# A change to a kernel

A Trainium2 kernel in raw Bass. Each change is traced through the code before it is run; then its result is given, and at the end why.

## The inputs

From the reference program:

~~~python
kernel_name = 'mk_adaln_ffn_d1_seqx_r8_42eab4'
~~~

The reference program's inputs, by name, type and shape:

~~~text
x: float32 [64, 32, 512]
cond_128: float32 [64, 128]
L0_cond_W0: float32 [128, 128]
L0_cond_b0: float32 [128]
L0_cond_W1: float32 [128, 128]
L0_cond_b1: float32 [128]
L0_cond_W2: float32 [128, 8]
L0_cond_b2: float32 [8]
L0_cond_weight: float32 [8, 32, 32, 1]
L0_cond_bias_k: float32 [8, 32]
L0_ffn_gate_w: float32 [512, 8]
L0_ffn_up_w: float32 [512, 1024]
L0_ffn_down_w: float32 [1024, 512]
L0_ffn_fc1_w: float32 [512, 256]
L0_ffn_fc2_w: float32 [256, 512]
L0_ffn_expert_w: float32 [256, 256]
L0_ffn_ln_gamma: float32 [512]
L0_ffn_ln_beta: float32 [512]
~~~

## The kernel

This version passes the check below. Parts that the changes do not touch are left out, as marked.

~~~python
import concourse.bass as bass
from concourse import mybir
from contextlib import ExitStack
def adaln_ffn_kernel(
    nc: bass.Bass,
    x: bass.AP,
    mlp: bass.AP,
    kernels: bass.AP,
    latents: bass.AP,
    experts: bass.AP,
    up_w: bass.AP,
    down_w: bass.AP,
    affine: bass.AP,
    out: bass.AP,
):
    fp32 = mybir.dt.float32
    f32r = mybir.dt.float32r
    ALU = mybir.AluOpType
    ACT = mybir.ActivationFunctionType
    AX = mybir.AxisListType
    NB, C, HID = x.shape
    D = mlp.shape[0]
    K = mlp.shape[1] - NB - 2 * D - 2
    LO, K2 = slice(0, K), 2 * K
    ONE_BITS = 0x3F800000
    INT = up_w.shape[1]
    LAT = experts.shape[0]
    NE = latents.shape[1] - LAT
    P = 128
    G = P // C
    NT = NB // G
    TB = 4
    TOK = TB * P
    NBLK = NT // TB
    HC, IC, LC = HID // P, INT // P, LAT // P
    FIRST, REST = slice(0, LAT + HID // 2), slice(LAT + HID // 2, LAT + HID)
    EPS = 1e-5
    WB = 4
    UP_COLS = [(0, 1), (1, 1), (2, 2), (4, 2), (6, 2)]
    DNC = IC // 4
    UP_BANK = [m % WB for m in range(IC)]
    LAT_BANK = [0, 1]
    GATE_BANK = 2
    MIX_BANK = [3, 5, 7, 0]
    MIX0_BANK = [5, 4, 5, 4]
    x_v = x.rearrange("(n g) c h -> (g c) n h", g=G)
    out_v = out.rearrange("(n g) c h -> (g c) n h", g=G)
    up_v = up_w.rearrange("(k p) n -> p k n", p=P)
# ... lines 49 to 52 left out
    aggb_dram = nc.dram_tensor("aggb_dram", (NB * C,), fp32).ap()
    ctx = ExitStack()
    with ctx:
        def sb(name, shape, dt=fp32):
            return ctx.enter_context(nc.sbuf_tensor(name, shape, dt))
        def sem(name):
            return ctx.enter_context(nc.semaphore(name))
# ... lines 60 to 67 left out
        h_hi = sb("h_hi", [P, HC, TOK], f32r)
        h_lo = sb("h_lo", [P, HC, TOK], f32r)
# ... lines 70 to 73 left out
        x_cur = sb("x_cur", [P, TB, HID])
# ... lines 75 to 88 left out
        agg = sb("agg", [P, NT, C])
        mix = sb("mix", [P, TB, P])
# ... lines 91 to 100 left out
        mlp_sb = sb("mlp_sb", [D, mlp.shape[1]])
# ... lines 102 to 111 left out
        weight_T = sb("weight_T", [P, C, K])
# ... lines 113 to 121 left out
        att_P = sb("att_P", [P, NT, K])
# ... lines 123 to 127 left out
        first_terms = relu_sq[:, :, :].rearrange("p a (t o k) -> p (a t) o k", o=C, k=K)
        next_terms = y_buf[:, :, :].rearrange("p a (t o k) -> p (a t) o k", o=C, k=K)
        bias_rows = sq_lo[:, 0, :]
        bias_parts = bias_rows[0:K2, :]
# ... lines 132 to 134 left out
        att_bias = y_buf[0:K2, 0, 0:TOK]
        aggb_rows = sb("aggb_rows", [NB, C])
        h_sum = [h_full[:, 0, :], h_full[:, 1, :], experts_sb[:, 0, 0:TOK], experts_sb[:, 1, 0:TOK]]
# ... lines 138 to 141 left out
        ones = sq_lo[:, 1, 0:P]
        half = sb("half", [P, 1])
        warm = sb("warm", [P, 1])
        ps = ctx.enter_context(nc.psum_tensor("ps", [P, 8, TOK], fp32))
        H1 = ps[:, 4, 0:2 * NB].rearrange("p (a b) -> p a b", a=2)
        H2 = ps[:, 4, 2 * NB:4 * NB].rearrange("p (a b) -> p a b", a=2)
        LOGIT = ps[0:NB, 2, 0:K]
        ATT_T = ps[0:K2, 4, 256:256 + NB]
        ATT_P = ps[:, 3, 0:NT * K].rearrange("p (t k) -> p t k", k=K)
        WEIGHT_T = ps[:, 5, 0:K * C]
        IDLE = ps[:, 0, 0:2 * P].rearrange("p (a n) -> p a n", a=2)
        GATE = ps[:, GATE_BANK, 0:P].rearrange("p (t r) -> p t r", t=TB)
        AGGB_ROWS = ps[0:NB, 2, 0:C]
        Q = [ps[:, 6, :], ps[:, 7, :]]
        SPREAD = ps[:, 3, 0:P]
        LAST = slice((TB - 1) * P, TB * P)
        lat_scaled = relu_sq[:, :, 0:P]
        def shared(t):
            return ps[:, 4 + t % 2, :]
        def routed(t):
            return ps[:, 6 + t % 2, :]
        def last_shared(half):
            return [shared(TB - 1), ps[:, LAT_BANK[0], :]][half][:, 0:HID // 2]
        mlp_loaded = [sem(f"mlp_loaded{i}") for i in range(2)]
        weight_loaded = sem("weight_loaded")
        bias_loaded = sem("bias_loaded")
        experts_loaded = [sem(f"experts_loaded{i}") for i in range(2)]
        b2_loaded = sem("b2_loaded")
        x_loaded = sem("x_loaded")
        first_x_loaded = sem("first_x_loaded")
# ... lines 172 to 177 left out
        const_ready = sem("const_ready")
        dve_const = sem("dve_const")
# ... lines 180 to 191 left out
        sel_ready = sem("sel_ready")
        weight_t_ready = sem("weight_t_ready")
        repeat_ready = sem("repeat_ready")
        padded = sem("padded")
# ... lines 196 to 200 left out
        attP_copied = sem("attP_copied")
        first_terms_ready = sem("first_terms_ready")
        first_agg_ready = sem("first_agg_ready")
        next_terms_ready = sem("next_terms_ready")
        next_agg_ready = sem("next_agg_ready")
        q_done = sem("q_done")
        q_hi_ready = sem("q_hi_ready")
        q_lo_ready = sem("q_lo_ready")
        attb_ready = sem("attb_ready")
        attb_hi_ready = [sem(f"attb_hi_ready{i}") for i in range(2)]
        attb_lo_ready = sem("attb_lo_ready")
        rows_done = sem("rows_done")
        rows_copied = sem("rows_copied")
        rows_stored = sem("rows_stored")
        aggb_loaded = sem("aggb_loaded")
        mix0_act = sem("mix0_act")
        mix0_dve = sem("mix0_dve")
        up_hi_ready = sem("up_hi_ready")
        up_lo_ready = sem("up_lo_ready")
        fc1_hi_ready = sem("fc1_hi_ready")
# ... lines 221 to 224 left out
        mix_done = sem("mix_done")
        h_ready = sem("h_ready")
        h_kept = sem("h_kept")
        h_hi_ready = sem("h_hi_ready")
        h_lo_ready = sem("h_lo_ready")
        up_done = sem("up_done")
        relu_done = sem("relu_done")
# ... lines 232 to 258 left out
        def wait_past(eng, semaphore, value):
            if not (isinstance(value, int) and value == 0):
                eng.wait_ge(semaphore, value)
        block = ctx.enter_context(nc.Block())
        @block.sync
        def _(sp):
            sp.dma_start(mlp_sb[:, 0:NB + D], mlp[:, 0:NB + D]).then_inc(mlp_loaded[0], 16)
            sp.dma_start(mlp_sb[:, NB + D:], mlp[:, NB + D:]).then_inc(mlp_loaded[1], 16)
            sp.dma_start(b2_rows[:, :], kernels[0, C * C + C:C * C + C + K].partition_broadcast(NB)
                         ).then_inc(b2_loaded, 16)
            sp.dma_start(experts_sb[:, :, FIRST], experts_v[:, :, FIRST]).then_inc(experts_loaded[0], 16)
            sp.dma_start(experts_sb[:, :, REST], experts_v[:, :, REST]).then_inc(experts_loaded[1], 16)
            def load_up(i):
                m, n = UP_COLS[i]
                cols = slice(m * P, (m + n) * P)
                sp.dma_start(up_raw[:, :, cols], up_v[:, :, cols]).then_inc(up_loaded[i], 16)
            load_up(0)
            sp.dma_start(x_cur[:, 0:2, :], x_v[:, 0:2, :]).then_inc(first_x_loaded, 16)
            sp.dma_start(x_cur[:, 2:TB, :], x_v[:, 2:TB, :]).then_inc(x_loaded, 16)
            for i in range(1, len(UP_COLS)):
                load_up(i)
            sp.wait_ge(rows_copied, 1)
            sp.dma_start(aggb_dram.rearrange("(b o) -> b o", o=C), aggb_rows[:, :]).then_inc(rows_stored, 16)
            sp.dma_start(latents_sb[:, :, :], latents_v).then_inc(latents_loaded, 16)
            sp.dma_start(affine_sb[:, :, :], affine.partition_broadcast(P)).then_inc(affine_loaded, 16)
            sp.wait_ge(rows_stored, 16)
            sp.dma_start(agg_b[:, TOK:], aggb_dram[TOK:].partition_broadcast(P)).then_inc(aggb_loaded, 16)
            sp.wait_ge(up_hi_ready, IC)
            sp.wait_ge(up_lo_ready, IC)
            for i in range(4):
                sp.dma_start(down_raw[:, i * DNC:(i + 1) * DNC, :],
                             down_v[:, i * DNC:(i + 1) * DNC, :]).then_inc(down_loaded[i], 16)
            def load_next_x(b):
                sp.wait_ge(mix_done, HC * (b + 1))
                sp.wait_ge(xbeta_ready, b + 1)
                sp.dma_start(x_cur[:, :, :], x_v[:, bass.ds((b + 1) * TB, TB), :]).then_inc(x_loaded, 16)
            def store_block(b, tiles=TB):
                for t in range(tiles):
                    sp.wait_ge(final_done, TB * b + t + 1)
                    sp.dma_start(out_v[:, bass.ds(b * TB + t, 1), :],
                                 out_buf[:, t:t + 1, :]).then_inc(stored[t], 16)
            with sp.Fori(0, NBLK - 1) as b:
                load_next_x(b)
                store_block(b)
            store_block(NBLK - 1, TB - 1)
            for half in (0, 1):
                cols = slice(half * HID // 2, (half + 1) * HID // 2)
                sp.wait_ge(final_done, NT + half)
                sp.dma_start(out_v[:, NT - 1:NT, cols], out_buf[:, TB - 1:TB, cols]).then_inc(stored[TB - 1], 16)
            for t in range(TB - 1):
                sp.wait_ge(stored[t], 16 * NBLK)
            sp.wait_ge(stored[TB - 1], 16 * (NBLK + 1))
        @block.gpsimd
        def _(pool):
            nc.gpsimd.memset(ident[:, :], 0.0).then_inc(zeroed, 1)
            pool.wait_ge(zeroed, 1)
            nc.gpsimd.affine_select(out=ident[:, :], in_=ident[:, :], compare_op=ALU.not_equal, fill=1.0,
                                    base=0, pattern=[[-1, P]], channel_multiplier=1).then_inc(const_ready, 1)
            nc.gpsimd.memset(mix[:, :, :], 0.0).then_inc(const_ready, 1)
            nc.gpsimd.memset(half[:, :], -0.5).then_inc(const_ready, 1)
            nc.gpsimd.memset(bias_rows.bitcast(mybir.dt.uint32), 0).then_inc(const_ready, 1)
            pool.wait_ge(bias_loaded, 16)
            pool.wait_ge(attT_copied, 1)
            for part in (0, 1):
                cols = slice(part * TOK // 2, (part + 1) * TOK // 2)
                seqs = slice(part * TOK // C // 2, (part + 1) * TOK // C // 2)
                nc.gpsimd.tensor_tensor(
                    att_bias[:, cols].rearrange("k (b o) -> k b o", o=C),
                    att_T[:, seqs].unsqueeze(2).to_broadcast([K2, TOK // C // 2, C]),
                    bias_raw.unsqueeze(1).to_broadcast([K2, TOK // C // 2, C]),
                    ALU.mult).then_inc(attb_ready, 1)
            second = slice(TOK // 2, TOK)
            pool.wait_ge(attb_ready, 2)
            nc.gpsimd.tensor_copy(bias_parts[:, second], att_bias[:, second]).then_inc(attb_hi_ready[1], 1)
            for part in (0, 1):
                cols = slice(part * TOK // 2, (part + 1) * TOK // 2)
                pool.wait_ge(attb_hi_ready[part], 1)
                nc.gpsimd.tensor_tensor(bias_parts[LO, cols], att_bias[LO, cols], bias_parts[LO, cols].bitcast(fp32),
                                        ALU.subtract).then_inc(attb_lo_ready, 1)
            pool.wait_ge(fc1_hi_ready, 1)
            nc.gpsimd.tensor_tensor(fc1_lo[:, :, :], fc1_raw, fc1_hi[:, :, :].bitcast(fp32),
                                    ALU.subtract).then_inc(fc1_lo_ready, 1)
            def next_mix(b):
                pool.wait_ge(mix_done, HC * (b + 1))
                pool.wait_ge(xbeta_ready, b + 1)
                pool.wait_ge(next_agg_ready, b + 1)
                for g in range(G):
                    if g > 0:
                        pool.wait_ge(mix_ready, G * b + g)
                    r = slice(g * C, (g + 1) * C)
                    nc.gpsimd.tensor_copy(mix[r, :, r], agg[r, bass.ds((b + 1) * TB, TB), :]).then_inc(mix_ready, 1)
            def x_plus_beta(b):
                pool.wait_ge(x_loaded, 16 * (b + 1))
                wait_past(pool, final_done, TB * b)
                nc.gpsimd.tensor_tensor(x_beta, x_cur[:, :, :],
                                        beta_b.unsqueeze(1).to_broadcast([P, TB, HID]),
                                        ALU.add).then_inc(xbeta_ready, 1)
            def inverse_deviations(b):
                for t in range(TB):
                    pool.wait_ge(mv_done, 2 * (TB * b + t + 1))
                    nc.gpsimd.tensor_tensor(rstd[:, :], mv[:, 1:2], half[:, :], ALU.pow).then_inc(rstd_done, 1)
            pool.wait_ge(affine_loaded, 16)
            pool.wait_ge(first_x_loaded, 16)
            pool.wait_ge(down_hi_ready, 2)
            pool.wait_ge(down_lo_ready, 2)
            def pool_block(b):
                x_plus_beta(b)
                next_mix(b)
                pool.wait_ge(mix_ready, G * (b + 1))
                inverse_deviations(b)
            pool_block(0)
# ... lines 370 to 373 left out
        @block.scalar
        def _(act):
            act.dma_start(weight_raw[:, :, :], weight_v).then_inc(weight_loaded, 16)
            act.dma_start(bias_sb[:, :], kernels[0:K2, C * C:]).then_inc(bias_loaded, 16)
            act.wait_ge(dve_const, 2)
            nc.scalar.activation(warm[:, :], warm[:, :], ACT.Gelu).then_inc(warmed, 1)
            act.wait_ge(mlp_loaded[1], 16)
            act.wait_ge(h1_done, 1)
            nc.scalar.activation(hid1[:, :], H1[:, 0, :], ACT.Gelu, bias=b0_sb).then_inc(gelu_done, 1)
# ... lines 383 to 393 left out
            act.wait_ge(attT_done, 1)
            nc.scalar.copy(att_T[:, :], ATT_T).then_inc(attT_copied, 1)
            def split_up(i):
                m, n = UP_COLS[i]
                cols = slice(m * P, (m + n) * P)
                act.wait_ge(up_loaded[i], 16)
                nc.scalar.copy(up_hi[:, :, cols], up_raw[:, :, cols]).then_inc(up_hi_ready, n)
            def q_high(lc):
                act.wait_ge(q_done, lc + 1)
                nc.scalar.copy(q_hi[:, lc, :], Q[lc]).then_inc(q_hi_ready, 1)
            def mix_high(b):
                for c in range(HC):
                    act.wait_ge(h_ready, HC * (b - 1) + c + 1)
                    nc.scalar.copy(h_hi[:, c, :], h_sum[c]).then_inc(h_hi_ready, 1)
            def first_mix_high(c):
                act.wait_ge(mix_done, c + 1)
                nc.scalar.copy(h_hi[:, c, :], ps[:, MIX0_BANK[c], :]).then_inc(h_hi_ready, 1)
            def keep_first_mix(c):
                act.wait_ge(h_lo_ready, c + 1)
                nc.scalar.copy(h_sum[c], ps[:, MIX0_BANK[c], :]).then_inc(h_kept, 1)
            split_up(0)
            first = slice(0, TOK // 2)
            act.wait_ge(const_ready, 4)
            act.wait_ge(attb_ready, 1)
            nc.scalar.copy(bias_parts[:, first], att_bias[:, first]).then_inc(attb_hi_ready[0], 1)
            act.wait_ge(first_agg_ready, 1)
            for g in range(G):
                r = slice(g * C, (g + 1) * C)
                nc.scalar.copy(mix[r, 0:2, r], agg[r, 0:2, :]).then_inc(mix0_act, 1)
            act.wait_ge(first_agg_ready, 2)
            for g in (0, 1):
                r = slice(g * C, (g + 1) * C)
                nc.scalar.copy(mix[r, 2:TB, r], agg[r, 2:TB, :]).then_inc(mix0_act, 1)
            act.wait_ge(rows_done, 1)
            nc.scalar.copy(aggb_rows[:, :], AGGB_ROWS).then_inc(rows_copied, 1)
            split_up(1)
            first_mix_high(0)
            act.wait_ge(first_terms_ready, 2)
            nc.scalar.copy(att_P[:, :, :], ATT_P).then_inc(attP_copied, 1)
            split_up(2)
            first_mix_high(1)
            keep_first_mix(0)
            split_up(3)
            keep_first_mix(1)
            split_up(4)
            first_mix_high(2)
            first_mix_high(3)
            act.wait_ge(q_done, LC)
            keep_first_mix(2)
            keep_first_mix(3)
            act.wait_ge(latents_loaded, 16)
            nc.scalar.copy(fc1_hi[:, :, :], fc1_raw).then_inc(fc1_hi_ready, 1)
            def relu_square(b, m):
                act.wait_ge(up_done, IC * b + m + 1)
                wait_past(act, sq_lo_ready, IC * b + max(m - 1, 0))
                nc.scalar.activation(relu_sq[:, m % 2, :], ps[:, UP_BANK[m], :], ACT.Relu).then_inc(relu_done, 1)
                act.wait_ge(relu_done, IC * b + m + 1)
                nc.scalar.activation(relu_sq[:, m % 2, :], relu_sq[:, m % 2, :], ACT.Square).then_inc(square_done, 1)
            def latent_gate(b):
                for lc in range(LC):
                    act.wait_ge(lat_done, LC * b + lc + 1)
                    nc.scalar.copy(lat_hi[:, lc, :], ps[:, LAT_BANK[lc], :]).then_inc(lat_hi_ready, 1)
                act.wait_ge(gate_done, G * (b + 1))
                nc.scalar.copy(gate_rows[:, :, :], GATE).then_inc(gate_copied, 1)
            def scale_routed(b, tiles=TB):
                act.wait_ge(top2_done, b + 1)
                for t in range(tiles):
                    act.wait_ge(routed_done, TB * b + t + 1)
                    wait_past(act, final_done, TB * b + max(t - 1, 0))
                    nc.scalar.mul(y_buf[:, t % 2, :], routed(t), top2[:, t:t + 1]).then_inc(scaled_done, 1)
            def down_high(i):
                ks = slice(i * DNC, (i + 1) * DNC)
                act.wait_ge(down_loaded[i], 16)
                nc.scalar.copy(down_hi[:, ks, :], down_raw[:, ks, :]).then_inc(down_hi_ready, 1)
# ... lines 468 to 493 left out
        def _(dve):
# ... lines 495 to 515 left out
            dve.wait_ge(b2_loaded, 16)
            nc.vector.tensor_tensor(logit_sb[:, :], LOGIT, b2_rows[:, :], ALU.add).then_inc(logit_ready, 1)
            dve.wait_ge(logit_ready, 1)
            nc.vector.tensor_reduce(neg_max[:, :], logit_sb[:, :], AX.X, ALU.max, negate=True).then_inc(max_done, 1)
            dve.wait_ge(exp_done, 1)
            nc.vector.reciprocal(exp_inv[:, :], exp_sum[:, :]).then_inc(inv_done, 1)
            dve.wait_ge(inv_done, 1)
            dve.wait_ge(sel_g_ready, 2)
            nc.vector.scalar_tensor_tensor(
                out=att_tiles[0:NB, :, :], in0=att_exp[:, :].unsqueeze(1).to_broadcast([NB, NT, K]),
                scalar=exp_inv[:, 0:1], in1=in_tile[:, :].unsqueeze(2).to_broadcast([NB, NT, K]),
                op0=ALU.mult, op1=ALU.mult).then_inc(att_tiles_ready, 1)
            dve.wait_ge(weightT_done, 1)
            nc.vector.tensor_copy(weight_T[:, :, :], WEIGHT_T.rearrange("p (k o) -> p o k", o=C)
                                  ).then_inc(weightT_copied, 1)
            dve.wait_ge(weightT_copied, 1)
            dve.wait_ge(attP_done, 1)
            for pair in (0, 1):
                ts = slice(2 * pair, 2 * pair + 2)
                nc.vector.tensor_tensor(
                    first_terms[:, ts, :, :], weight_T[:, :, :].unsqueeze(1).to_broadcast([P, 2, C, K]),
                    ATT_P[:, ts, :].unsqueeze(2).to_broadcast([P, 2, C, K]), ALU.mult).then_inc(first_terms_ready, 1)
                dve.wait_ge(first_terms_ready, pair + 1)
                nc.vector.tensor_reduce(agg[:, ts, :], first_terms[:, ts, :, :], AX.X, ALU.add
                                        ).then_inc(first_agg_ready, 1)
            def split_up(m, n=1):
                cols = slice(m * P, (m + n) * P)
                dve.wait_ge(up_hi_ready, m + n)
                nc.vector.tensor_tensor(up_lo[:, :, cols], up_raw[:, :, cols],
                                        up_hi[:, :, cols].bitcast(fp32), ALU.subtract).then_inc(up_lo_ready, n)
            def q_low(lc):
                dve.wait_ge(q_hi_ready, lc + 1)
                nc.vector.tensor_tensor(q_lo[:, lc, :], Q[lc], q_hi[:, lc, :].bitcast(fp32),
                                        ALU.subtract).then_inc(q_lo_ready, 1)
            def mix_bias(b, c):
                dve.wait_ge(mix_done, HC * b + c + 1)
                nc.vector.tensor_tensor(h_sum[c], ps[:, MIX_BANK[c], :],
                                        agg_b[:, bass.ds(b * TOK, TOK)], ALU.add).then_inc(h_ready, 1)
            def first_mix_low(c):
                dve.wait_ge(h_hi_ready, c + 1)
                nc.vector.tensor_tensor(h_lo[:, c, :], ps[:, MIX0_BANK[c], :], h_hi[:, c, :].bitcast(fp32),
                                        ALU.subtract).then_inc(h_lo_ready, 1)
            def spread_aggregate(b):
                if isinstance(b, int) and b == 0:
                    dve.wait_ge(attP_copied, 1)
                    dve.wait_ge(mix0_act, 6)
                else:
                    dve.wait_ge(mix_ready, G * b)
                nc.vector.tensor_tensor(
                    next_terms, weight_T[:, :, :].unsqueeze(1).to_broadcast([P, TB, C, K]),
                    att_P[:, bass.ds((b + 1) * TB, TB), :].unsqueeze(2).to_broadcast([P, TB, C, K]),
                    ALU.mult).then_inc(next_terms_ready, 1)
            def sum_aggregate(b):
                dve.wait_ge(next_terms_ready, b + 1)
                nc.vector.tensor_reduce(agg[:, bass.ds((b + 1) * TB, TB), :], next_terms, AX.X, ALU.add).then_inc(next_agg_ready, 1)
            def mix_low(b, c):
                dve.wait_ge(h_hi_ready, HC * b + c + 1)
                nc.vector.tensor_tensor(h_lo[:, c, :], h_sum[c], h_hi[:, c, :].bitcast(fp32),
                                        ALU.subtract).then_inc(h_lo_ready, 1)
            dve.wait_ge(const_ready, 2)
            dve.wait_ge(first_agg_ready, 2)
            for g in (2, 3):
                r = slice(g * C, (g + 1) * C)
                nc.vector.tensor_copy(mix[r, 2:TB, r], agg[r, 2:TB, :]).then_inc(mix0_dve, 1)
            split_up(0)
            split_up(1)
            first_mix_low(0)
            split_up(2)
            split_up(3)
            first_mix_low(1)
            split_up(4, 2)
            split_up(6, 2)
            first_mix_low(2)
            first_mix_low(3)
            def split_square(b, m):
                dve.wait_ge(square_done, IC * b + m + 1)
                nc.vector.tensor_copy(sq_hi[:, m, :], relu_sq[:, m % 2, :]).then_inc(sq_hi_ready, 1)
                dve.wait_ge(sq_hi_ready, IC * b + m + 1)
                nc.vector.tensor_tensor(sq_lo[:, m, :], relu_sq[:, m % 2, :], sq_hi[:, m, :].bitcast(fp32),
                                        ALU.subtract).then_inc(sq_lo_ready, 1)
            def latent_low(b):
                for lc in range(LC):
                    dve.wait_ge(lat_hi_ready, LC * b + lc + 1)
                    nc.vector.tensor_tensor(lat_lo[:, lc, :], ps[:, LAT_BANK[lc], :],
                                            lat_hi[:, lc, :].bitcast(fp32), ALU.subtract).then_inc(lat_lo_ready, 1)
            def top_two(b):
                dve.wait_ge(gate_copied, b + 1)
                nc.vector.transpose(logits[:, :, :].rearrange("p t e -> p (t e)"),
                                    gate_rows[:, :, :].rearrange("p t r -> p (t r)")).then_inc(gate_turned, 1)
                dve.wait_ge(latents_loaded, 16)
                dve.wait_ge(gate_turned, b + 1)
                for t in range(TB):
                    nc.vector.max(out=top8[:, t, :], in_=logits[:, t, 0:NE]).then_inc(top8_done, 1)
                dve.wait_ge(top8_done, TB * (b + 1))
                nc.vector.tensor_tensor(top2[:, :], top8[:, :, 0], top8[:, :, 1], ALU.add).then_inc(top2_done, 1)
# ... lines 611 to 660 left out
            def down_low(i):
                ks = slice(i * DNC, (i + 1) * DNC)
                dve.wait_ge(down_hi_ready, i + 1)
                nc.vector.tensor_tensor(down_lo[:, ks, :], down_raw[:, ks, :], down_hi[:, ks, :].bitcast(fp32),
                                        ALU.subtract).then_inc(down_lo_ready, 1)
# ... lines 666 to 721 left out
        def _(pe):
            def stay_warm(n):
                for i in range(n):
                    nc.tensor.matmul(IDLE, idle[:, :], idle[:, :].unsqueeze(1).to_broadcast([P, 2, P]),
                                     start=True, stop=True)
            def fold_expert(lc, half, m):
                cols = slice(half * HID // 2, (half + 1) * HID // 2)
                return nc.tensor.matmul(Q[lc][:, cols], expert_T[:, m, lc * P:(lc + 1) * P],
                                        fc2_raw[:, m, cols], start=(m == 0), stop=(m == LC - 1))
            pe.wait_ge(dve_const, 1)
            stay_warm(9)
            pe.wait_ge(mlp_loaded[0], 16)
            nc.tensor.matmul(H1, w0_sb, cond_T.unsqueeze(1).to_broadcast([D, 2, NB]),
                             start=True, stop=True).then_inc(h1_done, 1)
            stay_warm(2)
            pe.wait_ge(mlp_loaded[1], 16)
            pe.wait_ge(gelu_done, 1)
            nc.tensor.matmul(H2, w1_sb, hid1[:, :].unsqueeze(1).to_broadcast([D, 2, NB]),
                             start=True, stop=True).then_inc(h2_done, 1)
            stay_warm(2)
            pe.wait_ge(gelu_done, 2)
            nc.tensor.matmul(LOGIT, hid2[:, :], w2_sb, start=True, stop=True).then_inc(logit_done, 1)
            pe.wait_ge(weight_t_ready, 1)
            pe.wait_ge(repeat_ready, 1)
            nc.tensor.matmul(WEIGHT_T, repeat[:, :, :].rearrange("j g i -> j (g i)"), weight_pad,
                             start=True, stop=True).then_inc(weightT_done, 1)
            pe.wait_ge(experts_loaded[0], 16)
            fold_expert(0, 0, 0)
            pe.wait_ge(sel_ready, 1)
            pe.wait_ge(padded, 4)
            pe.wait_ge(att_tiles_ready, 1)
            nc.tensor.matmul(ATT_P.rearrange("p t k -> p (t k)"), sel[:, :, :].rearrange("b g i -> b (g i)"),
                             att_tiles[:, :, :].rearrange("b t k -> b (t k)"),
                             start=True, stop=True).then_inc(attP_done, 1)
            pe.wait_ge(const_ready, 1)
            pe.wait_ge(att_done, 1)
            nc.tensor.transpose(ATT_T, att[:, :, :].rearrange("b a k -> b (a k)"),
                                ident[0:NB, 0:NB]).then_inc(attT_done, 1)
            fold_expert(0, 0, 1)
            pe.wait_ge(bias_loaded, 16)
            pe.wait_ge(attT_copied, 1)
            nc.tensor.matmul(AGGB_ROWS, att_T[0:K, :], bias_raw[0:K, :], start=True, stop=True).then_inc(rows_done, 1)
            fold_expert(1, 0, 0)
            fold_expert(1, 0, 1)
            pe.wait_ge(experts_loaded[1], 16)
            fold_expert(0, 1, 0)
            fold_expert(0, 1, 1).then_inc(q_done, 1)
            def mix_chunk(b, c, bank):
                for t in range(TB):
                    last = nc.tensor.matmul(ps[:, bank, t * P:(t + 1) * P],
                                            x_cur[:, t, c * P:(c + 1) * P], mix[:, t, :], start=True, stop=True)
                last.then_inc(mix_done, 1)
            def first_mix_tiles(c, tiles):
                for t in tiles:
                    nc.tensor.matmul(ps[:, MIX0_BANK[c], t * P:(t + 1) * P], x_cur[:, t, c * P:(c + 1) * P],
                                     mix[:, t, :], start=(t == 0), stop=False)
            def first_mix_chunk(c, tiles=range(TB)):
                first_mix_tiles(c, tiles)
                if c == 0:
                    pe.wait_ge(attb_lo_ready, 2)
                nc.tensor.matmul(ps[:, MIX0_BANK[c], :], ones[:, :], bias_rows,
                                 start=False, stop=True).then_inc(mix_done, 1)
            pe.wait_ge(dve_const, 3)
            pe.wait_ge(first_x_loaded, 16)
            pe.wait_ge(mix0_act, G)
            first_mix_tiles(0, (0, 1))
            first_mix_tiles(1, (0, 1))
            pe.wait_ge(x_loaded, 16)
            pe.wait_ge(mix0_act, G + 2)
            pe.wait_ge(mix0_dve, 2)
            first_mix_chunk(0, (2, 3))
            first_mix_chunk(1, (2, 3))
            fold_expert(1, 1, 0)
            def three_products(dst, a_hi, a_lo, b_hi, b_lo, first, last):
                nc.tensor.matmul(dst, a_hi, b_hi, start=first, stop=False)
                nc.tensor.matmul(dst, a_hi, b_lo, start=False, stop=False)
                return nc.tensor.matmul(dst, a_lo, b_hi, start=False, stop=last)
            def up_chunk(m, c):
                cols = slice(m * P, (m + 1) * P)
                return three_products(ps[:, UP_BANK[m], :], up_hi[:, c, cols], up_lo[:, c, cols],
                                      h_hi[:, c, :], h_lo[:, c, :], c == 0, c == HC - 1)
            def up_first_block():
                pe.wait_ge(h_hi_ready, 1)
                for m in (0, 1):
                    pe.wait_ge(up_lo_ready, m + 1)
                    cols = slice(m * P, (m + 1) * P)
                    nc.tensor.matmul(ps[:, UP_BANK[m], :], up_hi[:, 0, cols], h_hi[:, 0, :], start=True, stop=False)
                    nc.tensor.matmul(ps[:, UP_BANK[m], :], up_lo[:, 0, cols], h_hi[:, 0, :], start=False, stop=False)
                pe.wait_ge(h_lo_ready, 1)
                for m in (0, 1):
                    nc.tensor.matmul(ps[:, UP_BANK[m], :], up_hi[:, 0, m * P:(m + 1) * P], h_lo[:, 0, :],
                                     start=False, stop=False)
                pe.wait_ge(up_lo_ready, 3)
                pe.wait_ge(rows_copied, 1)
                up_chunk(2, 0)
                pe.wait_ge(up_lo_ready, 4)
                pe.wait_ge(attP_copied, 1)
                up_chunk(3, 0)
                pe.wait_ge(h_kept, 1)
                first_mix_chunk(2)
                pe.wait_ge(h_lo_ready, 2)
                pe.wait_ge(h_kept, 2)
                first_mix_chunk(3)
                fold_expert(1, 1, 1).then_inc(q_done, 1)
                for c in range(1, HC):
                    pe.wait_ge(h_hi_ready, c + 1)
                    pe.wait_ge(h_lo_ready, c + 1)
                    for m in range(WB):
                        last = up_chunk(m, c)
                        if c == HC - 1:
                            last.then_inc(up_done, 1)
                for m in range(WB, IC):
                    pe.wait_ge(up_lo_ready, m + 1)
                    pe.wait_ge(relu_done, m - WB + 1)
                    for c in range(HC):
                        last = up_chunk(m, c)
                    last.then_inc(up_done, 1)
            def up_product(b):
                for m in range(IC):
                    if m >= WB:
                        pe.wait_ge(relu_done, IC * b + m - WB + 1)
                    for c in range(HC):
                        if m == 0:
                            pe.wait_ge(h_hi_ready, HC * b + c + 1)
                            pe.wait_ge(h_lo_ready, HC * b + c + 1)
                        last = up_chunk(m, c)
                    last.then_inc(up_done, 1)
            def latent_product(b):
                for lc in range(LC):
                    cols = slice(lc * P, (lc + 1) * P)
                    pe.wait_ge(relu_done, IC * b + WB + lc + 1)
                    for c in range(HC):
                        last = three_products(ps[:, LAT_BANK[lc], :], fc1_hi[:, c, cols], fc1_lo[:, c, cols],
                                              h_hi[:, c, :], h_lo[:, c, :], c == 0, c == HC - 1)
                    last.then_inc(lat_done, 1)
            def gate_product(b):
                pe.wait_ge(relu_done, IC * b + WB + LC + 1)
                pe.wait_ge(h_kept, HC)
                last = [None] * G
                for c in range(HC):
                    tokens = h_sum[c].rearrange("p (t q r) -> p q t r", q=G, r=C)
                    for q in range(G):
                        last[q] = nc.tensor.matmul(ps[q * C:q * C + NE, GATE_BANK, 0:P], gate_raw[:, c, :],
                                                   tokens[:, q, :, :], start=(c == 0), stop=(c == HC - 1),
                                                   tile_position=(0, q * C))
                for q in range(G):
                    last[q].then_inc(gate_done, 1)
# ... lines 869 to 934 left out
_OUTS = [((64, 32, 512), 'float32')]
def kernel(x, cond_128, L0_cond_W0, L0_cond_b0, L0_cond_W1, L0_cond_b1, L0_cond_W2, L0_cond_b2, L0_cond_weight,
# ... lines 937 to 948 left out
    one = _np.concatenate([weight.reshape(nk, -1), bias_k, b2_rows], axis=1)
    stacked = _np.zeros((32 + nk, one.shape[1]), one.dtype)
    for row in (0, nk, 32):
# ... lines 952 to 964 left out
    for name, value in ins.items():
        v = _np.ascontiguousarray(value)
        arrays[f"in_{name}_dram"] = v
        args.append(nc.dram_tensor(f"in_{name}_dram", v.shape, _mybir.dt.from_np(v.dtype), kind="ExternalInput").ap())
    for i, (shape, dtype) in enumerate(_OUTS):
        dt = _mybir.dt.from_np(_np.dtype(dtype))
        args.append(nc.dram_tensor(f"out_{i}_dram", shape, dt, kind="ExternalOutput").ap())
# ... lines 972 to 976 left out
~~~

## The check

Each version is built for the chip and then run in the instruction-level simulator with its race detector on. The run must end, and the outputs must be finite and agree with the reference within bounds. A version can fail by a data race, a semaphore race, a deadlock, NaN or inf, wrong values, a read of memory that it has not written, or a refusal by the build. The simulator fills memory that was never written with NaN and refuses most reads of bytes that still belong to an earlier tile.

## Change 1, to the kernel above

~~~diff
--- before.py
+++ after.py
@@ -42,7 +42,7 @@
     LAT_BANK = [0, 1]
     GATE_BANK = 2
     MIX_BANK = [3, 5, 7, 0]
-    MIX0_BANK = [5, 4, 5, 4]
+    MIX0_BANK = [2, 3, 4, 5]
     x_v = x.rearrange("(n g) c h -> (g c) n h", g=G)
     out_v = out.rearrange("(n g) c h -> (g c) n h", g=G)
     up_v = up_w.rearrange("(k p) n -> p k n", p=P)
@@ -147,11 +147,11 @@
         H2 = ps[:, 4, 2 * NB:4 * NB].rearrange("p (a b) -> p a b", a=2)
         LOGIT = ps[0:NB, 2, 0:K]
         ATT_T = ps[0:K2, 4, 256:256 + NB]
-        ATT_P = ps[:, 3, 0:NT * K].rearrange("p (t k) -> p t k", k=K)
+        ATT_P = ps[:, 1, 0:NT * K].rearrange("p (t k) -> p t k", k=K)
         WEIGHT_T = ps[:, 5, 0:K * C]
         IDLE = ps[:, 0, 0:2 * P].rearrange("p (a n) -> p a n", a=2)
         GATE = ps[:, GATE_BANK, 0:P].rearrange("p (t r) -> p t r", t=TB)
-        AGGB_ROWS = ps[0:NB, 2, 0:C]
+        AGGB_ROWS = ps[0:NB, 0, 2 * P:2 * P + C]
         Q = [ps[:, 6, :], ps[:, 7, :]]
         SPREAD = ps[:, 3, 0:P]
         LAST = slice((TB - 1) * P, TB * P)
@@ -213,8 +213,6 @@
         rows_copied = sem("rows_copied")
         rows_stored = sem("rows_stored")
         aggb_loaded = sem("aggb_loaded")
-        mix0_act = sem("mix0_act")
-        mix0_dve = sem("mix0_dve")
         up_hi_ready = sem("up_hi_ready")
         up_lo_ready = sem("up_lo_ready")
         fc1_hi_ready = sem("fc1_hi_ready")
@@ -263,20 +261,15 @@
         @block.sync
         def _(sp):
             sp.dma_start(mlp_sb[:, 0:NB + D], mlp[:, 0:NB + D]).then_inc(mlp_loaded[0], 16)
-            sp.dma_start(mlp_sb[:, NB + D:], mlp[:, NB + D:]).then_inc(mlp_loaded[1], 16)
             sp.dma_start(b2_rows[:, :], kernels[0, C * C + C:C * C + C + K].partition_broadcast(NB)
                          ).then_inc(b2_loaded, 16)
             sp.dma_start(experts_sb[:, :, FIRST], experts_v[:, :, FIRST]).then_inc(experts_loaded[0], 16)
+            sp.dma_start(x_cur[:, 0:2, :], x_v[:, 0:2, :]).then_inc(first_x_loaded, 16)
             sp.dma_start(experts_sb[:, :, REST], experts_v[:, :, REST]).then_inc(experts_loaded[1], 16)
-            def load_up(i):
-                m, n = UP_COLS[i]
+            sp.dma_start(x_cur[:, 2:TB, :], x_v[:, 2:TB, :]).then_inc(x_loaded, 16)
+            for i, (m, n) in enumerate(UP_COLS):
                 cols = slice(m * P, (m + n) * P)
                 sp.dma_start(up_raw[:, :, cols], up_v[:, :, cols]).then_inc(up_loaded[i], 16)
-            load_up(0)
-            sp.dma_start(x_cur[:, 0:2, :], x_v[:, 0:2, :]).then_inc(first_x_loaded, 16)
-            sp.dma_start(x_cur[:, 2:TB, :], x_v[:, 2:TB, :]).then_inc(x_loaded, 16)
-            for i in range(1, len(UP_COLS)):
-                load_up(i)
             sp.wait_ge(rows_copied, 1)
             sp.dma_start(aggb_dram.rearrange("(b o) -> b o", o=C), aggb_rows[:, :]).then_inc(rows_stored, 16)
             sp.dma_start(latents_sb[:, :, :], latents_v).then_inc(latents_loaded, 16)
@@ -327,9 +320,6 @@
                     att_T[:, seqs].unsqueeze(2).to_broadcast([K2, TOK // C // 2, C]),
                     bias_raw.unsqueeze(1).to_broadcast([K2, TOK // C // 2, C]),
                     ALU.mult).then_inc(attb_ready, 1)
-            second = slice(TOK // 2, TOK)
-            pool.wait_ge(attb_ready, 2)
-            nc.gpsimd.tensor_copy(bias_parts[:, second], att_bias[:, second]).then_inc(attb_hi_ready[1], 1)
             for part in (0, 1):
                 cols = slice(part * TOK // 2, (part + 1) * TOK // 2)
                 pool.wait_ge(attb_hi_ready[part], 1)
@@ -359,6 +349,7 @@
                     nc.gpsimd.tensor_tensor(rstd[:, :], mv[:, 1:2], half[:, :], ALU.pow).then_inc(rstd_done, 1)
             pool.wait_ge(affine_loaded, 16)
             pool.wait_ge(first_x_loaded, 16)
+            pool.wait_ge(const_ready, 4)
             pool.wait_ge(down_hi_ready, 2)
             pool.wait_ge(down_lo_ready, 2)
             def pool_block(b):
@@ -374,6 +365,7 @@
         @block.scalar
         def _(act):
             act.dma_start(weight_raw[:, :, :], weight_v).then_inc(weight_loaded, 16)
+            act.dma_start(mlp_sb[:, NB + D:], mlp[:, NB + D:]).then_inc(mlp_loaded[1], 16)
             act.dma_start(bias_sb[:, :], kernels[0:K2, C * C:]).then_inc(bias_loaded, 16)
             act.wait_ge(dve_const, 2)
             nc.scalar.activation(warm[:, :], warm[:, :], ACT.Gelu).then_inc(warmed, 1)
@@ -411,36 +403,27 @@
             def keep_first_mix(c):
                 act.wait_ge(h_lo_ready, c + 1)
                 nc.scalar.copy(h_sum[c], ps[:, MIX0_BANK[c], :]).then_inc(h_kept, 1)
-            split_up(0)
-            first = slice(0, TOK // 2)
             act.wait_ge(const_ready, 4)
-            act.wait_ge(attb_ready, 1)
-            nc.scalar.copy(bias_parts[:, first], att_bias[:, first]).then_inc(attb_hi_ready[0], 1)
-            act.wait_ge(first_agg_ready, 1)
-            for g in range(G):
-                r = slice(g * C, (g + 1) * C)
-                nc.scalar.copy(mix[r, 0:2, r], agg[r, 0:2, :]).then_inc(mix0_act, 1)
-            act.wait_ge(first_agg_ready, 2)
-            for g in (0, 1):
-                r = slice(g * C, (g + 1) * C)
-                nc.scalar.copy(mix[r, 2:TB, r], agg[r, 2:TB, :]).then_inc(mix0_act, 1)
+            for part in (0, 1):
+                cols = slice(part * TOK // 2, (part + 1) * TOK // 2)
+                act.wait_ge(attb_ready, part + 1)
+                nc.scalar.copy(bias_parts[:, cols], att_bias[:, cols]).then_inc(attb_hi_ready[part], 1)
             act.wait_ge(rows_done, 1)
             nc.scalar.copy(aggb_rows[:, :], AGGB_ROWS).then_inc(rows_copied, 1)
+            act.wait_ge(first_terms_ready, TB)
+            nc.scalar.copy(att_P[:, :, :], ATT_P).then_inc(attP_copied, 1)
+            split_up(0)
             split_up(1)
-            first_mix_high(0)
-            act.wait_ge(first_terms_ready, 2)
-            nc.scalar.copy(att_P[:, :, :], ATT_P).then_inc(attP_copied, 1)
+            for c in range(HC):
+                first_mix_high(c)
             split_up(2)
-            first_mix_high(1)
             keep_first_mix(0)
+            keep_first_mix(1)
             split_up(3)
-            keep_first_mix(1)
-            split_up(4)
-            first_mix_high(2)
-            first_mix_high(3)
             act.wait_ge(q_done, LC)
             keep_first_mix(2)
             keep_first_mix(3)
+            split_up(4)
             act.wait_ge(latents_loaded, 16)
             nc.scalar.copy(fc1_hi[:, :, :], fc1_raw).then_inc(fc1_hi_ready, 1)
             def relu_square(b, m):
@@ -530,13 +513,12 @@
                                   ).then_inc(weightT_copied, 1)
             dve.wait_ge(weightT_copied, 1)
             dve.wait_ge(attP_done, 1)
-            for pair in (0, 1):
-                ts = slice(2 * pair, 2 * pair + 2)
-                nc.vector.tensor_tensor(
-                    first_terms[:, ts, :, :], weight_T[:, :, :].unsqueeze(1).to_broadcast([P, 2, C, K]),
-                    ATT_P[:, ts, :].unsqueeze(2).to_broadcast([P, 2, C, K]), ALU.mult).then_inc(first_terms_ready, 1)
-                dve.wait_ge(first_terms_ready, pair + 1)
-                nc.vector.tensor_reduce(agg[:, ts, :], first_terms[:, ts, :, :], AX.X, ALU.add
+            for t in range(TB):
+                nc.vector.tensor_tensor(first_terms[:, t, :, :], weight_T[:, :, :],
+                                        ATT_P[:, t, :].unsqueeze(1).to_broadcast([P, C, K]),
+                                        ALU.mult).then_inc(first_terms_ready, 1)
+                dve.wait_ge(first_terms_ready, t + 1)
+                nc.vector.tensor_reduce(agg[:, t, :], first_terms[:, t, :, :], AX.X, ALU.add
                                         ).then_inc(first_agg_ready, 1)
             def split_up(m, n=1):
                 cols = slice(m * P, (m + n) * P)
@@ -558,7 +540,6 @@
             def spread_aggregate(b):
                 if isinstance(b, int) and b == 0:
                     dve.wait_ge(attP_copied, 1)
-                    dve.wait_ge(mix0_act, 6)
                 else:
                     dve.wait_ge(mix_ready, G * b)
                 nc.vector.tensor_tensor(
@@ -572,21 +553,13 @@
                 dve.wait_ge(h_hi_ready, HC * b + c + 1)
                 nc.vector.tensor_tensor(h_lo[:, c, :], h_sum[c], h_hi[:, c, :].bitcast(fp32),
                                         ALU.subtract).then_inc(h_lo_ready, 1)
-            dve.wait_ge(const_ready, 2)
-            dve.wait_ge(first_agg_ready, 2)
-            for g in (2, 3):
-                r = slice(g * C, (g + 1) * C)
-                nc.vector.tensor_copy(mix[r, 2:TB, r], agg[r, 2:TB, :]).then_inc(mix0_dve, 1)
             split_up(0)
             split_up(1)
-            first_mix_low(0)
-            split_up(2)
-            split_up(3)
-            first_mix_low(1)
+            for c in range(HC):
+                first_mix_low(c)
+            split_up(2, 2)
             split_up(4, 2)
             split_up(6, 2)
-            first_mix_low(2)
-            first_mix_low(3)
             def split_square(b, m):
                 dve.wait_ge(square_done, IC * b + m + 1)
                 nc.vector.tensor_copy(sq_hi[:, m, :], relu_sq[:, m % 2, :]).then_inc(sq_hi_ready, 1)
@@ -730,68 +703,69 @@
                                         fc2_raw[:, m, cols], start=(m == 0), stop=(m == LC - 1))
             pe.wait_ge(dve_const, 1)
             stay_warm(9)
+            pe.wait_ge(const_ready, 1)
             pe.wait_ge(mlp_loaded[0], 16)
             nc.tensor.matmul(H1, w0_sb, cond_T.unsqueeze(1).to_broadcast([D, 2, NB]),
                              start=True, stop=True).then_inc(h1_done, 1)
-            stay_warm(2)
+            stay_warm(3)
+            pe.wait_ge(dve_const, 3)
+            pe.wait_ge(sel_ready, 1)
+            pe.wait_ge(padded, 4)
+            pe.wait_ge(repeat_ready, 1)
             pe.wait_ge(mlp_loaded[1], 16)
             pe.wait_ge(gelu_done, 1)
             nc.tensor.matmul(H2, w1_sb, hid1[:, :].unsqueeze(1).to_broadcast([D, 2, NB]),
                              start=True, stop=True).then_inc(h2_done, 1)
-            stay_warm(2)
+            stay_warm(3)
+            pe.wait_ge(weight_t_ready, 1)
             pe.wait_ge(gelu_done, 2)
             nc.tensor.matmul(LOGIT, hid2[:, :], w2_sb, start=True, stop=True).then_inc(logit_done, 1)
-            pe.wait_ge(weight_t_ready, 1)
-            pe.wait_ge(repeat_ready, 1)
             nc.tensor.matmul(WEIGHT_T, repeat[:, :, :].rearrange("j g i -> j (g i)"), weight_pad,
                              start=True, stop=True).then_inc(weightT_done, 1)
             pe.wait_ge(experts_loaded[0], 16)
             fold_expert(0, 0, 0)
-            pe.wait_ge(sel_ready, 1)
-            pe.wait_ge(padded, 4)
+            fold_expert(0, 0, 1)
             pe.wait_ge(att_tiles_ready, 1)
             nc.tensor.matmul(ATT_P.rearrange("p t k -> p (t k)"), sel[:, :, :].rearrange("b g i -> b (g i)"),
                              att_tiles[:, :, :].rearrange("b t k -> b (t k)"),
                              start=True, stop=True).then_inc(attP_done, 1)
-            pe.wait_ge(const_ready, 1)
             pe.wait_ge(att_done, 1)
             nc.tensor.transpose(ATT_T, att[:, :, :].rearrange("b a k -> b (a k)"),
                                 ident[0:NB, 0:NB]).then_inc(attT_done, 1)
-            fold_expert(0, 0, 1)
+            fold_expert(1, 0, 0)
             pe.wait_ge(bias_loaded, 16)
             pe.wait_ge(attT_copied, 1)
             nc.tensor.matmul(AGGB_ROWS, att_T[0:K, :], bias_raw[0:K, :], start=True, stop=True).then_inc(rows_done, 1)
-            fold_expert(1, 0, 0)
             fold_expert(1, 0, 1)
-            pe.wait_ge(experts_loaded[1], 16)
-            fold_expert(0, 1, 0)
-            fold_expert(0, 1, 1).then_inc(q_done, 1)
             def mix_chunk(b, c, bank):
                 for t in range(TB):
                     last = nc.tensor.matmul(ps[:, bank, t * P:(t + 1) * P],
                                             x_cur[:, t, c * P:(c + 1) * P], mix[:, t, :], start=True, stop=True)
                 last.then_inc(mix_done, 1)
-            def first_mix_tiles(c, tiles):
-                for t in tiles:
-                    nc.tensor.matmul(ps[:, MIX0_BANK[c], t * P:(t + 1) * P], x_cur[:, t, c * P:(c + 1) * P],
-                                     mix[:, t, :], start=(t == 0), stop=False)
-            def first_mix_chunk(c, tiles=range(TB)):
-                first_mix_tiles(c, tiles)
-                if c == 0:
-                    pe.wait_ge(attb_lo_ready, 2)
+            def first_mix_tile(t):
+                pe.wait_ge(first_agg_ready, t + 1)
+                for shift in range(HC):
+                    for g in range(G):
+                        c = (g + shift) % HC
+                        r = slice(g * C, (g + 1) * C)
+                        nc.tensor.matmul(ps[:, MIX0_BANK[c], t * P + g * C:t * P + (g + 1) * C],
+                                         x_cur[r, t, c * P:(c + 1) * P], agg[r, t, :],
+                                         start=(t == 0 and shift == 0), stop=False, tile_position=(g * C, 0))
+            pe.wait_ge(first_x_loaded, 16)
+            first_mix_tile(0)
+            pe.wait_ge(experts_loaded[1], 16)
+            fold_expert(0, 1, 0)
+            first_mix_tile(1)
+            fold_expert(0, 1, 1).then_inc(q_done, 1)
+            pe.wait_ge(x_loaded, 16)
+            first_mix_tile(2)
+            fold_expert(1, 1, 0)
+            first_mix_tile(3)
+            pe.wait_ge(attb_lo_ready, 2)
+            for c in range(HC):
                 nc.tensor.matmul(ps[:, MIX0_BANK[c], :], ones[:, :], bias_rows,
                                  start=False, stop=True).then_inc(mix_done, 1)
-            pe.wait_ge(dve_const, 3)
-            pe.wait_ge(first_x_loaded, 16)
-            pe.wait_ge(mix0_act, G)
-            first_mix_tiles(0, (0, 1))
-            first_mix_tiles(1, (0, 1))
-            pe.wait_ge(x_loaded, 16)
-            pe.wait_ge(mix0_act, G + 2)
-            pe.wait_ge(mix0_dve, 2)
-            first_mix_chunk(0, (2, 3))
-            first_mix_chunk(1, (2, 3))
-            fold_expert(1, 1, 0)
+            fold_expert(1, 1, 1).then_inc(q_done, 1)
             def three_products(dst, a_hi, a_lo, b_hi, b_lo, first, last):
                 nc.tensor.matmul(dst, a_hi, b_hi, start=first, stop=False)
                 nc.tensor.matmul(dst, a_hi, b_lo, start=False, stop=False)
@@ -801,9 +775,11 @@
                 return three_products(ps[:, UP_BANK[m], :], up_hi[:, c, cols], up_lo[:, c, cols],
                                       h_hi[:, c, :], h_lo[:, c, :], c == 0, c == HC - 1)
             def up_first_block():
+                pe.wait_ge(rows_copied, 1)
+                pe.wait_ge(attP_copied, 1)
+                pe.wait_ge(up_lo_ready, 2)
                 pe.wait_ge(h_hi_ready, 1)
                 for m in (0, 1):
-                    pe.wait_ge(up_lo_ready, m + 1)
                     cols = slice(m * P, (m + 1) * P)
                     nc.tensor.matmul(ps[:, UP_BANK[m], :], up_hi[:, 0, cols], h_hi[:, 0, :], start=True, stop=False)
                     nc.tensor.matmul(ps[:, UP_BANK[m], :], up_lo[:, 0, cols], h_hi[:, 0, :], start=False, stop=False)
@@ -811,28 +787,18 @@
                 for m in (0, 1):
                     nc.tensor.matmul(ps[:, UP_BANK[m], :], up_hi[:, 0, m * P:(m + 1) * P], h_lo[:, 0, :],
                                      start=False, stop=False)
-                pe.wait_ge(up_lo_ready, 3)
-                pe.wait_ge(rows_copied, 1)
-                up_chunk(2, 0)
-                pe.wait_ge(up_lo_ready, 4)
-                pe.wait_ge(attP_copied, 1)
-                up_chunk(3, 0)
-                pe.wait_ge(h_kept, 1)
-                first_mix_chunk(2)
-                pe.wait_ge(h_lo_ready, 2)
-                pe.wait_ge(h_kept, 2)
-                first_mix_chunk(3)
-                fold_expert(1, 1, 1).then_inc(q_done, 1)
                 for c in range(1, HC):
-                    pe.wait_ge(h_hi_ready, c + 1)
                     pe.wait_ge(h_lo_ready, c + 1)
-                    for m in range(WB):
+                    for m in (0, 1):
                         last = up_chunk(m, c)
                         if c == HC - 1:
                             last.then_inc(up_done, 1)
-                for m in range(WB, IC):
+                for m in range(2, IC):
                     pe.wait_ge(up_lo_ready, m + 1)
-                    pe.wait_ge(relu_done, m - WB + 1)
+                    if m < WB:
+                        pe.wait_ge(h_kept, m - 1)
+                    else:
+                        pe.wait_ge(relu_done, m - WB + 1)
                     for c in range(HC):
                         last = up_chunk(m, c)
                     last.then_inc(up_done, 1)
~~~

### Trace

1. The diff, in its order.
 - Banks: `MIX0_BANK` becomes [2,3,4,5]; `ATT_P` moves from bank 3 to 1; `AGGB_ROWS` moves from bank 2 to bank 0, columns 256:288.
 - `mix0_act` and `mix0_dve` go.
 - SP: the second `mlp_sb` load moves to ACT, and the x loads move earlier.
 - Pool: the second-half hi copy and its `attb_ready` wait go; `const_ready` 4 is added.
 - ACT: both halves of the hi copy, the `att_P` copy after `first_terms_ready` 4, no copies into `mix`, and `split_up`, high and keep reordered.
 - DVE: terms and sums per tile t; the order of splits and lows changes; the `mix` copies go.
 - PE: waits move earlier, folds shift, and `first_mix_tile` uses 32-row tiles on `agg`. `up_first_block` accumulates banks 0 and 1 first, then m=2..7.

2. Sizes: NB=64, C=32, HID=512, so G=4, NT=16, TOK=512, HC=4. `first_terms` (four tiles of 32·K from 2·512) gives K=8. `ATT_P` takes 128 columns of bank 1. `IDLE` is bank 0 columns 0:256, so `AGGB_ROWS` 256:288 neither overlaps it nor leaves the bank.

3. Does `first_mix_tile` compute the old product? The old `mix[r,t,r]` was block diagonal, holding `agg[r,t,:]`. Output column t·128+g·32+o of bank c is the sum over partitions 32g..32g+31 of x times agg. The new matmul has K=32, M=128, N=32 and writes exactly those columns. For t=0, g=3, shift=1: c=0, bank 2, columns 96:128. Each (c,g) pair occurs once per t. The value is the same.

4. Do the start flags hold? At t=0, shift=0, g=0..3 go with start to banks 2,3,4,5, one each. Each clears all bits of its bank and sets columns 32g:32g+32. At shift 1, bank 2 receives g=3 columns with clear bits, so they are overwritten. By t=3 the rest are written likewise. After 16 writes per bank all 512 columns are set, and the bias matmul with `start=False` adds. This is the first-matmul-only idiom with disjoint columns that the Trainium skill gives on its PSUM page. No column is added to stale data.

5. Is the tiled matmul legal? Operands start at partitions 0, 32, 64 and 96, matching `tile_position=(g*C, 0)`; the output starts at partition 0. Both operands are fp32, as before. Nothing to refuse is visible.

6. Can two row tiles write one bank at once? The PSUM page says different row tiles may not. Issue order for t=0: banks 2,3,4,5, then 3,4,5,2. Bank 3 is written by g=1 at index 1 and by g=0 at index 4, three matmuls apart. From shift 3 to the next t, bank 2 is written at index 13 (g=1) and 16 (g=0), again three. The rotation keeps four neighbours in different banks, but no semaphore separates index 1 from 4. The tensor-engine page has matmuls start and end in program order, and the columns are disjoint; on silicon some overlap at the tail remains thinkable. There is no cross-engine pair here. It stays the residual risk.

7. Who used banks 2 to 5 before? Bank 2 is `LOGIT`, read by DVE, with `logit_ready` waited on. Bank 5 is `WEIGHT_T`, with `weightT_copied` waited on. Both precede `first_agg_ready`, which PE awaits at t+1. Bank 4 held `ATT_T`; PE waits `attT_copied` before `AGGB_ROWS`. Bank 3 has no earlier printed user. The order is established.

8. Is `ATT_P` in bank 1 touched by two engines? DVE reads it in four multiplies; ACT waits `first_terms_ready` TB=4, so all four are complete. PE writes bank 1 only after `attP_copied`. `AGGB_ROWS` in bank 0 is read by ACT; PE waits `rows_copied` before up. After the last `stay_warm(3)` no printed idle matmul follows.

9. What did the removed Pool wait guard? Pool subtracts from `att_bias` cols 0:256 after `attb_hi_ready[0]`, which ACT gives after `attb_ready` 1; cols 256:512 follow ACT's wait for 2. Both Pool products are therefore awaited through ACT. ACT's `const_ready` 4 covers the zeroed rows, and that reaches PE by `attb_lo_ready` 2. `ones` is covered by `dve_const` 3, now earlier.

10. The wait removed from `spread_aggregate(0)`: it writes `y_buf`, where `att_bias` lives. Before it DVE passed `first_mix_low(3)`, hence `h_hi_ready` 4, `mix_done` 4 and `attb_lo_ready` 2; ACT's reads precede those. `agg` 0:4 is not rewritten there, since the first target is 4:8. `mix` is now first filled by Pool in `next_mix`, after the memset that its new `const_ready` 4 covers.

11. Deadlock over the reordered queues? ACT: `rows_done` needs PE's `attT_copied`, already given. `first_terms_ready` 4 needs only `attP_done` and DVE. Splits 0 and 1 give `up_hi_ready` 2; DVE's two splits give `up_lo_ready` 2. Highs need `mix_done` 1..4, which need `first_agg_ready` 4. ACT split 2 gives 4 for DVE's `split_up(2, 2)`; split 3 gives 6. `q_done` 2 comes from `fold_expert(1, 1, 1)`, before up. Split 4 gives 8. PE m=2 waits `up_lo_ready` 3 and `h_kept` 1; m=3 waits 4 and 2; m=4 waits 5 and `relu_done` 1; m=7 waits 8 and 4. `up_done` totals 2+6=8. No cycle appears.

12. PE now waits for `sel_ready`, `padded` 4 and `repeat_ready` before H2, and `weight_t_ready` before `LOGIT`. Their producers sit in the left-out lines 383-393 or 495-515. Were one behind `h2_done` or `logit_done`, PE would stop; the printed lines do not show it.

13. Bank reuse in up: bank 2 is read by high(0), low(0) and keep(0). PE has `h_lo_ready` 4 and `h_kept` 1 before m=2. Bank 3 is the same with 2. Banks 4 and 5 are read by keeps 2 and 3, which ACT does before any relu; later PE work waits on `relu_done`. Banks 4 and 5 were the old `MIX0_BANK` too. `keep_first_mix(2)` overwrites `experts_sb` only after `q_done` 2.

14. Folds keep their old order, each half finished before the other's start, so no Q bits are cleared early. Half 1 follows `experts_loaded[1]`. `x_cur` tiles 0 and 1 follow `first_x_loaded`; tiles 2 and 3 follow `x_loaded`. The moved `mlp_sb` load keeps its own semaphore and disjoint columns.

15. Weighing: no printed fault stands. The riskiest new access is the row-tiled writes into shared banks, which `c = (g + shift) % HC` rotates and PE order closes; the second is the hidden producers of `padded`. The forecast is a pass.

Verdict before the run: it passes the check (chance of passing: 82 in 100).

### Result

The version failed with a data race.

~~~text
PsumBankConflict: PSUM bank conflict (core 0): PE WRITE(ps) and the earlier PE WRITE(ps) both use PSUM bank 3, partitions 0-31, and nothing orders them: the earlier instruction is PE instruction #28 and engine PE is only synchronized with PE instructions through #23. PSUM collision: two Tensor Engine matmuls from different row tiles (stationary operands at SBUF partitions 32 and 0, tiling mode 32x128) write the same PSUM bank quadrant (partitions 0-127 and 0-127) without ordering. The PE array runs different row tiles of one tiling mode concurrently; on trn2 this is NRT error 1004 (PSUM_COLLISION) at 4 or more fp32 columns per matmul and silently wrong sums at 1-2 columns.
Prior Instruction I-1170 :  PE Matmult out=[dt.float32@ps_set+1568:[[4096, 128], [1, 32]]] in=[dt.float32@agg_set+16384:[[512, 32], [1, 32]], dt.float32@x_cur_set+65664:[[2048, 32], [1, 128]]] start_tensor_calc=True stop_tensor_calc=False tile_size=(32, 128) tile_position=(32, 0) 
Current Instruction I-1173 :  PE Matmult out=[dt.float32@ps_set+1536:[[4096, 128], [1, 32]]] in=[dt.float32@agg_set:[[512, 32], [1, 32]], dt.float32@x_cur_set+128:[[2048, 32], [1, 128]]] start_tensor_calc=False stop_tensor_calc=False tile_size=(32, 128) tile_position=(0, 0) 
Prior Instruction Traceback:
  File
~~~

## Trying a fix

Step 6. Its index 1 is PE #28, I-1170, tile (32, 0), g=1, offset 1568, bank 3 column 32; its index 4 is I-1173, tile (0, 0), g=0, offset 1536. PE is synchronized only through #23. Each rotation needs completion of the last; the traceback is cut.

~~~diff
--- before.py
+++ after.py
@@ -214,4 +214,5 @@
         rows_stored = sem("rows_stored")
         aggb_loaded = sem("aggb_loaded")
+        mix0_tiled = sem("mix0_tiled")
         up_hi_ready = sem("up_hi_ready")
         up_lo_ready = sem("up_lo_ready")
@@ -746,4 +747,5 @@
                 pe.wait_ge(first_agg_ready, t + 1)
                 for shift in range(HC):
+                    wait_past(pe, mix0_tiled, G * (HC * t + shift))
                     for g in range(G):
                         c = (g + shift) % HC
@@ -751,5 +753,6 @@
                         nc.tensor.matmul(ps[:, MIX0_BANK[c], t * P + g * C:t * P + (g + 1) * C],
                                          x_cur[r, t, c * P:(c + 1) * P], agg[r, t, :],
-                                         start=(t == 0 and shift == 0), stop=False, tile_position=(g * C, 0))
+                                         start=(t == 0 and shift == 0), stop=False, tile_position=(g * C, 0)
+                                         ).then_inc(mix0_tiled, 1)
             pe.wait_ge(first_x_loaded, 16)
             first_mix_tile(0)
@@ -762,4 +765,5 @@
             fold_expert(1, 1, 0)
             first_mix_tile(3)
+            pe.wait_ge(mix0_tiled, G * HC * TB)
             pe.wait_ge(attb_lo_ready, 2)
             for c in range(HC):
~~~

Each shift issues four matmuls into four different banks, then PE waits for every increment issued so far: 4, 8, up to 60, and 64 before the bias matmuls. No increment is left uncounted, and every waited one is already issued, so no deadlock arises. One semaphore is added where two were removed. What remains is a second fault hidden behind this one, such as the left-out producers or the reordered bank readers. Chance of passing: 85 in 100.

The patched version passed the check.

The pass confirms that ordering the rotations closes the reported race and shows no second fault; the patched version was not run on a chip. The patch cures the fault but adds more order than needed: a matmul need only follow the previous one on its own bank, and each wait covers all four banks, so overlap across rotations is given up. Whether the bias matmuls need the wait for 64 was not tested alone.

## Why change 1 failed

The fault is the row-tiled write into shared banks. `c = (g + shift) % HC` chooses the bank by c, while the start partition of `x_cur[r, ...]`, `g * C`, which `tile_position=(g * C, 0)` only matches, chooses the row tile by g, so each of banks 2 to 5 receives all four row tiles.

The rule is in the Trainium skill's PSUM page: software must synchronise different row tiles on one bank, and disjoint columns do not lift it. Issue order is not completion of the earlier matmul, and the waits on `first_agg_ready` stand only between tiles t, on DVE's work.

Before the change nothing had to be ordered here: `first_mix_tiles` read all 128 partitions of `x_cur` and `mix`, so it used the full rows of the array and no second row tile.

A chip would be exposed too: the page measures error 1004 from 4 fp32 columns, and these write 32. Whether a spacing of three always overlaps was not run.

The trace in hindsight. Step 6 found the place and then let it go. It wrote that "no semaphore separates index 1 from 4", exactly the pair reported, but leaned on "matmuls start and end in program order, and the columns are disjoint" and called it residual risk. Step 15 went further: "PE order closes". Its "no printed fault stands" was false, since both matmuls of the reported pair are in the printed lines.

Two things were assumed unchecked: that in-order start and end keep row tiles apart, though the tensor-engine page shows them running concurrently about 4 ns apart; and that disjoint columns help, though the PSUM page guards by bank and quadrant, not by address. "There is no cross-engine pair here" was beside the point, since the rule covers TensorE against TensorE. `tile_position=(g * C, 0)` beside a bank index that every g reaches was enough to settle it.

Step 6 also treated index 13 and index 16 as three matmuls apart; between tiles 0 and 1 `fold_expert(0, 1, 0)` is issued as well. Its line that the rotation keeps four neighbours in different banks is false: indices 1 to 4 write banks 3, 4, 5 and 3, so only three neighbours are always in different banks. The patched version puts a wait at exactly that seam, where one rotation meets the next.

To carry over. When a change splits a matmul into row tiles, list the PSUM bank each row tile writes: two row tiles of one tiling mode on one bank and quadrant without a synchronising wait or an explicit drain are a fault, and rotating the banks, disjoint columns or PE issue order do not order them.
